# A change to a kernel

A Trainium2 kernel in raw Bass. Each change is traced through the code before it is run; then its result is given, and at the end why.

## The inputs

From the reference program:

~~~python
kernel_name = 'mk_perceiver_d2_seqx_r8_9d4441'
~~~

The reference program's inputs, by name, type and shape:

~~~text
x: float32 [128, 32, 128]
ctx_1024: float32 [128, 257, 128]
L0_xattn_Wk: float32 [128, 128]
L0_xattn_Wv: float32 [128, 128]
L0_xattn_bv: float32 [128]
L0_xattn_Wq: float32 [128, 128]
L0_xattn_bq: float32 [128]
L0_xattn_Wo: float32 [128, 128]
L0_xattn_bo: float32 [128]
L0_attn_Wq: float32 [128, 128]
L0_attn_bq: float32 [128]
L0_attn_Wk: float32 [128, 128]
L0_attn_bk: float32 [128]
L0_attn_Wv: float32 [128, 128]
L0_attn_bv: float32 [128]
L0_attn_Wpos: float32 [128, 128]
L0_attn_Wf: float32 [128, 128]
L0_attn_bf: float32 [128]
L0_attn_u: float32 [16, 8]
L0_attn_v: float32 [16, 8]
L0_attn_gamma: float32 [128]
L0_attn_beta: float32 [128]
L0_ffn_Wg: float32 [128, 8]
L0_ffn_alpha: float32 [8]
L0_ffn_ln_w: float32 [8, 128]
L0_ffn_ln_b: float32 [8, 128]
L0_ffn_fc1_w: float32 [8, 128, 512]
L0_ffn_fc1_b: float32 [8, 512]
L0_ffn_fc2_w: float32 [8, 512, 128]
L0_ffn_fc2_b: float32 [8, 128]
L1_xattn_Wq: float32 [128, 128]
L1_xattn_Wk: float32 [128, 128]
L1_xattn_Wv: float32 [128, 128]
L1_xattn_Wo: float32 [128, 128]
L1_xattn_bo: float32 [128]
L1_attn_w_q: float32 [128, 128]
L1_attn_w_k: float32 [128, 32]
L1_attn_w_v: float32 [128, 32]
L1_attn_w_o: float32 [128, 128]
L1_attn_norm_w: float32 [128]
L1_ffn_router_w: float32 [8, 128]
L1_ffn_w1: float32 [8, 128, 512]
L1_ffn_w2: float32 [8, 512, 128]
~~~

## The kernel

This version passes the check below. Parts that the changes do not touch are left out, as marked.

~~~python
from contextlib import ExitStack
import numpy as np
import concourse.bass as bass
from concourse import mybir
from concourse.alu_op_type import AluOpType as ALU
F32 = mybir.dt.float32
I32 = mybir.dt.int32
U32 = mybir.dt.uint32
ACT = mybir.ActivationFunctionType
AX = mybir.AxisListType
DS = bass.ds
P = 128
D = 128
SEQS, LEN = 128, 32
CTX = 257
B4 = P // LEN
TILES = SEQS // B4
HALF = TILES // 2
H, HD = 16, 8
G, H4 = 4, 4
KC = 86
CHUNKS = ((0, 86), (86, 86), (172, 85))
# ... lines 23 to 85 left out
class Tile:
    def __init__(self, step, p, stage, halves=HALF, unroll=2):
        self.half, self.par, self.unroll = step + (p - stage) // unroll, (p - stage) % unroll, unroll
        self.two = self.par % 2
        self.known = isinstance(step, int)
        self.live = not self.known or 0 <= self.half < halves
# ... lines 92 to 94 left out
    def cols(self, width=P):
        return DS(self.n * width, width) if not self.known else slice(self.n * width, (self.n + 1) * width)
    def nth(self, each=1):
        return (self.n + 1) * each
    def nth_of_pair(self, each=1):
        return (self.half + 1) * each
    def past(self, back=1):
        return not self.known or self.n >= back
# ... lines 103 to 106 left out
    def before(self, back=1, each=1):
        return (self.n + 1 - back) * each
def over_tiles(eng, stages, work, halves=HALF, unroll=2):
    if unroll > 2:
        halves = halves * 2 // unroll
    lag = -(-stages // unroll)
    first = lag + 1
    for step in range(first):
        for p in range(unroll):
            work(lambda s, a=step, b=p: Tile(a, b, s, halves, unroll))
    with eng.Fori(first, halves) as step:
        for p in range(unroll):
            work(lambda s, a=step, b=p: Tile(a, b, s, halves, unroll))
    for step in range(halves, halves + lag):
        for p in range(unroll):
            work(lambda s, a=step, b=p: Tile(a, b, s, halves, unroll))
def each_step(count, work):
    for n in range(count):
        work(n, lambda stage: Tile(n // 2, n % 2, stage))
class Tail:
    def __init__(self, m, name, forms, scratch=None):
        self.m, self.forms = m, forms
        self.bnst, self.mv, self.rstd = scratch or (m.bnst, m.mv, m.rstd)
        self.x_new = m.sem(name + "_x_new")
        self.stats_done = m.sem(name + "_stats_done")
        self.mv_ready = m.sem(name + "_mv_ready")
        self.kept = m.sem(name + "_mv_kept")
        self.pool_step = m.sem(name + "_norm_step")
        self.steps = 1 + 3 * len(forms)
        self.group_steps = 3 + 3 * len(forms)
    def dve(self, dve, t):
# ... lines 138 to 140 left out
        nc.vector.bn_stats(self.bnst[:, t.par, :], m.X[:, t.cols()]).then_inc(self.stats_done, 1)
# ... lines 142 to 172 left out
    def keep(self, dve, t):
# ... lines 174 to 176 left out
        nc.vector.bn_stats(self.bnst[:, t.par, :], m.X[:, t.cols()]).then_inc(self.stats_done, 1)
# ... lines 178 to 197 left out
    def pool(self, pool, t):
# ... lines 199 to 204 left out
        for out, a, b in self.forms:
            r = self.rstd[:, 0:1]
            for n, (dst, x, y, op) in enumerate(((r, mv[:, 1:2], a, ALU.mult), (r, r, b, ALU.add),
                                                 (out[:, t.cols(1)], r, C_POW, ALU.pow))):
# ... lines 209 to 211 left out
        nc.gpsimd.tensor_tensor(m.MEAN[:, t.cols(1)], mv[:, 0:1], m.const[:, C_ONES:C_ONES + 1],
                                ALU.mult).then_inc(self.pool_step, 1)
def normed(m, out, t, factor):
    return m.nc.vector.tensor_scalar(out, m.X[:, t.cols()], m.MEAN[:, t.cols(1)], factor[:, t.cols(1)],
                                     ALU.subtract, ALU.mult)
class Chip:
# ... lines 218 to 223 stand in the diff
    x_in = [m.sem("x_in_a"), m.sem("x_in_b")]
# ... lines 225 to 231 stand in the diff
    ones_row = c[0:1, C_ONES:C_ONES + P]
    ws = m.w
    with nc.Block() as block:
        @block.sync
        def _(sp):
            for n in range(2):
                sp.dma_start(m.X[:, n * 2048:(n + 1) * 2048].rearrange("p (t d) -> p t d", d=D),
# ... lines 239 to 247 stand in the diff
            mm = nc.tensor.matmul
            one = dict(start=True, stop=True)
            mm(m.ps[0][:, 0:D], ws["Wq0"][:, :], ws["Wk0"][:, :], **one)
            mm(m.ps[0][:, D:D + 1], ws["Wk0"][:, :], m.cols[:, m.c_bq0:m.c_bq0 + 1], **one)
            mm(m.ps[1][:, 0:D], ws["Wv0"][:, :], ws["Wo0T"][:, :], **one).then_inc(folded, 1)
            bias = [("bv0", "Wo0T", 0), ("bv_a", "Wf", 1), (None, None, 2)]
            for n, (vec, wt, row) in enumerate(bias):
                dst = m.ps[2 + n][:, 0:D]
                if vec:
                    k = m.colidx[vec]
                    mm(dst, m.cols[:, k:k + 1].broadcast_to([D, P]), ws[wt][:, :], start=True, stop=False)
                mm(dst, ones_row, m.rows[0:1, row * D:(row + 1) * D], start=not vec, stop=True).then_inc(folded, 1)
# ... lines 260 to 263 left out
        def _(dve):
# ... lines 265 to 267 left out
            nc.vector.tensor_copy(m.last_values[:, :], m.ps[6][:, 0:D]).then_inc(last_done, 1)
# ... lines 269 to 274 left out
            for n, dst in enumerate((m.b0, m.bA, m.bX)):
# ... lines 276 to 280 left out
                    [P, H4, G, LEN]), ALU.mult).then_inc(evac, 1)
            for k, (a, b) in enumerate(((m.colidx["bq_a"], m.colidx["u"]), (m.colidx["bq_a"], m.colidx["v"]))):
                nc.vector.tensor_tensor(m.bqu[:, k:k + 1], m.cols[:, a:a + 1], m.cols[:, b:b + 1],
                                        ALU.add).then_inc(evac, 1)
# ... lines 285 to 298 stand in the diff
    ps = m.ps
# ... lines 300 to 314 stand in the diff
            elif a.past():
                pe.wait_ge(s[read_a], a.before())
            if b.live and b.past():
# ... lines 318 to 343 stand in the diff
                if t.live:
                    pe.wait_ge(s["probs"], t.nth())
                    if t.past():
                        pe.wait_ge(s["pT"], t.before())
                    for c, (k0, rows) in enumerate(CHUNKS):
                        last = nc.tensor.transpose(ps[5][:rows, c * P:(c + 1) * P], prob[:, t.par, k0:k0 + rows], ident)
                    last.then_inc(s["pT_ps"], 1)
                t = at(6)
                if t.live:
                    pe.wait_ge(s["oT"], t.nth())
                    if t.past():
                        pe.wait_ge(tail.x_new, t.before())
                    nc.tensor.matmul(ps[7][:, 0:D], oT[:, t.par, :], m.N0[:, :], start=True, stop=True).then_inc(s["y_ps"], 1)
                t, t2 = at(1), at(9)
                if t.live or t2.live:
                    bank_read(pe, t, t2, "q", "q2")
# ... lines 360 to 362 left out
                if t2.live:
                    pe.wait_ge(s["z2T"], t2.nth())
                    nc.tensor.matmul(ps[2][:, P:2 * P], m.w["Wq_a"][:, :], z2T[:, t2.par, :],
                                     start=True, stop=True).then_inc(s["q2_ps"], 1)
                t = at(5)
                if t.live:
# ... lines 369 to 374 stand in the diff
                    bank_read(pe, t, t2, "zT", "z2T")
                if t.live:
                    pe.wait_ge(s["z"], t.nth())
                    nc.tensor.transpose(ps[0][:, 0:P], z[:, t.par, :], ident).then_inc(s["zT_ps"], 1)
                if t2.live:
                    pe.wait_ge(s["z2"], t2.nth())
                    nc.tensor.transpose(ps[0][:, P:2 * P], z2[:, t2.par, :], ident).then_inc(s["z2T_ps"], 1)
# ... lines 382 to 401 stand in the diff
                if t.live:
                    act.wait_ge(s["q_ps"], t.nth())
                    if t.past(2):
                        act.wait_ge(s["scores"], t.before(2))
                    nc.scalar.activation(qT[:, t.par, :], ps[2][:, 0:P], ACT.Identity, scale=s0,
                                         bias=m.c0[:, 0:1]).then_inc(s["q"], 1)
                if t2.live:
                    nc.scalar.activation(m.QV[:, t2.cols()], ps[2][:, P:2 * P], ACT.Identity,
                                         bias=m.bqu[:, 1:2]).then_inc(s["q2"], 1)
                t = at(2)
                if t.live:
                    act.wait_ge(s["maxed"], t.nth())
                    if t.past(2):
                        act.wait_ge(s["pT_ps"], t.before(2))
                        act.wait_ge(s["recip"], t.before(2))
                    nc.scalar.activation(prob[:, t.par, :], ps[3 + t.par][:, 0:CTX], ACT.Exp,
# ... lines 418 to 420 left out
                if t2.live:
                    act.wait_ge(s["z2T_ps"], t2.nth())
                if t.live:
# ... lines 424 to 426 left out
                    nc.scalar.activation(zT[:, t.par, :], ps[0][:, 0:P], ACT.Copy).then_inc(s["zT"], 1)
                if t2.live:
                    if t2.past(2):
                        act.wait_ge(s["q2_ps"], t2.before(2))
                    nc.scalar.activation(z2T[:, t2.par, :], ps[0][:, P:2 * P], ACT.Identity,
                                         scale=m.cols[:, gamma:gamma + 1],
                                         bias=m.cols[:, beta:beta + 1]).then_inc(s["z2T"], 1)
                t = at(5)
                if t.live:
# ... lines 436 to 438 left out
                    nc.scalar.activation(oT[:, t.par, :], ps[1][:, 0:P], ACT.Copy).then_inc(s["oT"], 1)
                t = at(4)
                if t.live:
                    act.wait_ge(s["o_ps"], t.nth())
                    act.wait_ge(s["recip"], t.nth())
                    if t.past(2):
# ... lines 445 to 454 stand in the diff
                        dve.wait_ge(s["zT_ps"], t.before(2))
                    normed(m, z[:, t.par, :], t, m.RZ).then_inc(s["z"], 1)
                t = at(2)
                if t.live:
                    dve.wait_ge(s["scores"], t.nth())
                    if t.past(2):
                        dve.wait_ge(s["probs"], t.before(2))
                    nc.vector.tensor_reduce(nmax[:, t.par:t.par + 1], ps[3 + t.par][:, 0:CTX], AX.X, ALU.max,
                                            negate=True).then_inc(s["maxed"], 1)
                t = at(3)
                if t.live:
                    dve.wait_ge(s["pT_ps"], t.nth())
                    if t.past(2):
                        dve.wait_ge(s["o_ps"], t.before(2))
                    nc.vector.tensor_copy(pT[:85, t.par, 2, :], ps[5][:85, 2 * P:3 * P])
                    nc.vector.tensor_copy(pT[:KC, t.par, 0:2, :], ps[5][:KC, 0:2 * P]).then_inc(s["pT"], 1)
                    if t.past(2):
                        dve.wait_ge(s["o"], t.before(2))
                    nc.vector.reciprocal(recip[:, t.par:t.par + 1], total[:, t.par:t.par + 1]).then_inc(s["recip"], 1)
                t = at(6)
                if t.live:
                    dve.wait_ge(s["y_ps"], t.nth())
                    dve.wait_ge(s["xb"], t.nth())
                    nc.vector.tensor_tensor(m.X[:, t.cols()], ps[7][:, 0:D], xb[:, t.par, :],
                                            ALU.add).then_inc(tail.x_new, 1)
                    tail.dve(dve, t)
                t = at(7)
                if t.live:
                    dve.wait_ge(tail.pool_step, t.nth(tail.steps))
# ... lines 484 to 493 stand in the diff
                        pool.wait_ge(tail.x_new, t.before(2))
                    nc.gpsimd.tensor_tensor(xb[:, t.par, :], m.X[:, t.cols()], m.b0[:, :], ALU.add).then_inc(s["xb"], 1)
# ... lines 496 to 508 stand in the diff
    moved_a = m.sem("p3_moved_a")
    with ExitStack() as own, nc.Block() as block:
        rows = own.enter_context(nc.sbuf_tensor("p3_rows", [P, 4, H * LEN], F32))
        @block.tensor
        def _(pe):
            for i in range(LEN):
# ... lines 515 to 517 left out
                last = nc.tensor.matmul(bank[:, :, 0:i + 1], m.QV[:, i::LEN], m.ptab[:, :, LEN - i:LEN + 1],
                                        start=True, stop=(i == LEN - 1))
                if i < LEN - 1:
                    last = nc.tensor.matmul(bank[:, :, i + 1:LEN], m.QV[:, i + 1::LEN], m.ptab[:, :, 0:LEN - 1 - i],
                                            start=False, stop=True)
                last.then_inc(done, 1)
        @block.vector
        def _(dve):
            for i in range(0, LEN, 2):
# ... lines 527 to 529 left out
                nc.vector.tensor_copy(rows[:, i % 4, :], ps[i % 8][:, :]).then_inc(moved, 1)
        @block.scalar
        def _(act):
            for i in range(1, LEN, 2):
# ... lines 534 to 536 left out
                nc.scalar.activation(rows[:, i % 4, :], ps[i % 8][:, :], ACT.Copy).then_inc(moved_a, 1)
        @block.sync
        def _(sp):
            for i in range(LEN):
                sp.wait_ge(moved_a if i % 2 else moved, i // 2 + 1)
                sp.dma_start(m.bd_dram[:, :, i, :], rows[:, i % 4, :].rearrange(
# ... lines 543 to 545 left out
class Routing:
    GROUP = 4
    READY = 8
    AFTER = 16
    TOP = 12
    def __init__(self, m, name, layer, sb, own, tail, turned_ps, logit_ps, rank_ps, o_ps, zT_ps):
# ... lines 552 to 555 left out
        self.o_done, self.zT_done = o_ps, zT_ps
        self.s = {n: m.sem(name + "_" + n) for n in (
            "loaded", "z", "zT_ps", "zT", "logit_ps", "logits", "rev", "top", "sum", "carry", "rank_ps", "ranked", "prod",
            "slotf", "slot", "dest", "pad", "x", "count_ps", "step", "exp", "mapped", "gaps", "pads")}
        self.scattered = m.sem(name + "_scattered")
        part = lambda n, shape, dt=F32: own.enter_context(nc.sbuf_tensor(name + "_" + n, shape, dt))
# ... lines 562 to 569 left out
        self.both, self.pairs, self.sums = (part(n, [P, 2, 2 + T, E]) for n in ("both", "pairs", "sums"))
# ... lines 571 to 578 left out
        self.full, self.before = part("full", [P, E, TILES]), part("before", [P, E, E])
# ... lines 580 to 595 left out
    def sp_gaps(self, sp):
        m, s = self.m, self.s
        sp.wait_ge(s["gaps"], 1)
        for e in range(E):
            n = sp.value_load(self.count_i[0:1, e:e + 1], min_val=0, max_val=TOKENS)
            sp.dma_start(m.xs_dram[DS(n + e * REGION, P), :], self.pad[:, e, :]).then_inc(s["mapped"], 16)
# ... lines 602 to 627 left out
    def pe_turn(self, pe, n):
        m, s = self.m, self.s
        g, j = self.group_at(n, 2, 2)
        if g is not None:
# ... lines 632 to 634 left out
            for i in range(2):
                t = 2 * pair + i
                pe.wait_ge(s["z"], t + 1)
                last = m.nc.tensor.transpose(self.turned_ps[:, i * P:(i + 1) * P], self.z[:, t % self.GROUP, :],
                                             m.const[:, C_ID:C_ID + P])
            last.then_inc(s["zT_ps"], 1)
    def pe_logits(self, pe, n):
        m, s = self.m, self.s
        g, j = self.group_at(n, 3, 2)
        if g is not None:
# ... lines 645 to 650 left out
            for i in range(2):
                col = (2 * j + i) * E
                last = m.nc.tensor.matmul(self.logit_ps[:, col:col + E], self.zT[:, pair % 2, i * P:(i + 1) * P],
# ... lines 654 to 763 left out
        l, r, eq, at = self.logits[:, :, :], self.rest[:, :, :], self.same[:, :, :], self.spot[:, :]
# ... lines 765 to 786 left out
        r, eq, at = self.rest[:, :, :], self.same[:, :, :], self.spot[:, :]
        one, two = self.most[:, :, 0], self.most[:, :, 1]
        first, second = self.hots[:, g * T:(g + 1) * T, 0, :], self.hots[:, g * T:(g + 1) * T, 1, :]
        both, pairs, sums = self.both[:, now], self.pairs[:, now], self.sums[:, now]
# ... lines 791 to 837 left out
        count_i, full, before, job = self.count_i, self.full, self.before, self.job
# ... lines 839 to 895 left out
def self_attention(m, name, relative):
    nc, ps, c = m.nc, m.ps, m.const
# ... lines 898 to 903 left out
    ident = c[:, C_ID:C_ID + P]
    col = lambda n: m.cols[:, m.colidx[n]:m.colidx[n] + 1]
    scale = float(D if relative else HD) ** -0.5
    STEPS = TILES + Routing.AFTER
    quad = m.quad[:, :].rearrange("p (g n) -> p g n", g=G)
    zT_ps, oT_ps = ps[4][:, 0:P], ps[4][:, P:2 * P]
    q_ps, k_ps, q2_ps = ps[5][:, 0:P], ps[5][:, P:2 * P], ps[5][:, 2 * P:3 * P]
    v_ps, o_ps = ps[6], ps[7]
    y_ps = quad[:, 0, P:2 * P]
    FOLDS = range(16, 16 + E)
    with ExitStack() as own, nc.Block() as block:
        sb = lambda n, shape: own.enter_context(nc.sbuf_tensor(name + "_" + n, shape, F32))
# ... lines 916 to 921 left out
        mx, recip = sb("mx", [P, 2, H]), sb("recip", [P, 2, H])
        o, oT, xb, zres = (sb(n, [P, 2, P]) for n in ("o", "oT", "xb", "zres"))
# ... lines 924 to 937 left out
        def _(sp):
            by_rows = m.bd_dram.rearrange("s h i n -> s (h i) n")
            def work(n, at):
                t = at(2)
                if t.live:
                    if t.past(2):
                        sp.wait_ge(s["summed"], t.before(2))
                    sp.dma_start(bd[:, t.par, :].rearrange("p (b n) -> p b n", b=B4),
                                 by_rows[t.cols(B4)].rearrange("b p n -> p b n")).then_inc(bd_in[t.par], 16)
                    if 1 <= t.n <= E:
                        load_expert(m, sp, 0, t.n - 1, s["experts_in"])
                    if t.n == 1:
                        for dst, src in ((m.ln_w, "ln_wT"), (m.ln_b, "ln_bT"), (m.b1, "b1_T")):
                            sp.dma_start(dst[:, :], m.a[src]).then_inc(s["experts_in"], 16)
                    if t.n == E + 1:
                        sp.dma_start(m.bias[:, :].rearrange("p (e f) -> p e f", e=E)[:, :, 0:D],
                                     m.a["b2"].rearrange("p (e d) -> p e d", e=E)).then_inc(s["experts_in"], 16)
# ... lines 955 to 960 left out
        def _(pe):
            mm = nc.tensor.matmul
            def work(n, at):
                t = at(3)
                if t.live:
# ... lines 966 to 971 left out
                    for b in range(B4):
                        for g in range(G):
                            rows, keys = slice(32 * g, 32 * g + 32), slice(b * LEN, (b + 1) * LEN)
                            last = mm(quad[:, g, keys], q_all[rows, t.par, b], kT[rows, t.par, keys],
# ... lines 976 to 993 left out
                if t.live:
                    if t.past():
                        pe.wait_ge(s["v"], t.before(1, H4))
                    for b in range(B4):
                        last = mm(v_ps[:, b * D:(b + 1) * D], zT4[:, t.par, b], wv, start=True, stop=True)
# ... lines 999 to 1017 left out
                if relative and n in FOLDS:
                    e = FOLDS.index(n)
                    pe.wait_ge(s["experts_in"], 16 * (2 * E + 4))
                    for k in range(e * FC, (e + 1) * FC):
                        last = mm(bias_ps[:, k:k + 1], m.w1[:, k * P:(k + 1) * P], m.ln_b[:, e:e + 1],
# ... lines 1023 to 1026 left out
                if t.live:
                    pe.wait_ge(s["pT"], t.nth())
                    pe.wait_ge(s["v"], t.nth(H4))
                    for b in range(B4):
                        for g in range(G):
                            w, n = H4 * (HD + 1), b * G + g
                            last = mm(o_ps[b * LEN:(b + 1) * LEN, g * w:(g + 1) * w],
# ... lines 1034 to 1039 left out
        def _(act):
            def work(n, at):
# ... lines 1042 to 1075 left out
                if t.live:
# ... lines 1077 to 1080 left out
                    for h in range(H4):
                        rows = slice(h * LEN, (h + 1) * LEN)
# ... lines 1083 to 1095 left out
        def _(dve):
# ... lines 1097 to 1108 left out
            def work(n, at):
# ... lines 1110 to 1184 left out
        def _(pool):
            def work(n, at):
                routing.pool_tail(pool, n)
                routing.pool_scatter(pool, n, 0)
                t = at(3)
                if t.live:
                    pool.wait_ge(s["maxed"], t.nth())
                    sc = by_head(score[:, t.par, :])
                    nc.gpsimd.tensor_tensor(sc, sc, mx[:, t.par, :].unsqueeze(2).broadcast_to([P, H, LEN]),
                                            ALU.subtract).then_inc(s["shifted"], 1)
                t = at(4)
                if t.live:
                    if t.past(2):
                        pool.wait_ge(tail.x_new, t.before(2))
                    if relative:
                        more = m.bA[:, :]
                    else:
                        pool.wait_ge(s["zres"], t.nth())
                        more = zres[:, t.par, :]
                    nc.gpsimd.tensor_tensor(xb[:, t.par, :], m.X[:, t.cols()], more, ALU.add).then_inc(s["xb"], 1)
                routing.pool_scatter(pool, n, 1)
# ... lines 1206 to 1208 left out
def relative_attention(m):
    self_attention(m, "p4", True)
def causal_attention(m):
    self_attention(m, "p8", False)
def cross_many_heads(m):
    nc, ps, c = m.nc, m.ps, m.const
    LAST = 2 * P
# ... lines 1216 to 1219 left out
    ctx_in = [m.sem("p6_ctx_in_a"), m.sem("p6_ctx_in_b")]
# ... lines 1221 to 1224 left out
    ident = c[:, C_ID:C_ID + P]
# ... lines 1226 to 1232 left out
    with ExitStack() as own, nc.Block() as block:
        sb = lambda n, shape: own.enter_context(nc.sbuf_tensor("p6_" + n, shape, F32))
        ctxT = sb("ctxT", [P, 2, B4, CTX])
        z, zT, oT, xb = (sb(n, [P, 2, P]) for n in ("z", "zT", "oT", "xb"))
# ... lines 1237 to 1243 left out
        halves, recip = sb("halves", [P, 2, LEN]), sb("recip", [P, LEN])
# ... lines 1245 to 1248 left out
        last_values = m.vl_dram.rearrange("(t b) (g e) -> g t b e", b=B4, g=G)
        def seq(t, b, back=0):
            return t.unit(b, back, B4)
        def past(t, b, back):
            return t.past_unit(b, back, B4)
        @block.sync
        def _(sp):
            def work(at):
                t = at(0)
                if t.live:
                    if t.past(2):
                        sp.wait_ge(joined.x_new, t.before(2))
                    sp.dma_start(y[:, t.par, :], results[t.cols(), :]).then_inc(y_in[t.par], 16)
                t = at(2)
                if t.live:
                    if t.past(2):
                        sp.wait_ge(s["kv_ps"], t.before(2, B4))
                    sp.dma_start(ctxT[:, t.par], m.ctxT_dram[:, t.cols(B4 * CTX)].rearrange(
                        "d (b k) -> d b k", k=CTX)).then_inc(ctx_in[t.par], 16)
                    if t.past(2):
                        sp.wait_ge(s["sums_ps"], t.before(2, B4))
                    for g in range(G):
                        sp.dma_start(vl[32 * g:32 * g + 1, t.par, :, g, :], last_values[g:g + 1, DS(t.n, 1)].rearrange(
                            "g a b e -> g (a b) e")).then_inc(vl_in[t.par], 16)
                    if t.known and 1 <= t.n <= E:
                        load_expert(m, sp, 1, t.n - 1, experts_in)
# ... lines 1275 to 1278 left out
        def _(pe):
            mm = nc.tensor.matmul
            def scores_turned(t, b, following):
# ... lines 1282 to 1289 left out
                for n in range(2):
                    for g in range(G):
                        rows = slice(32 * g, 32 * g + 32)
                        mm(out[g][:, n * P:(n + 1) * P], kT[rows, b, n * P:(n + 1) * P], q_all[rows, t.par, b],
                           start=True, stop=False, tile_position=(32 * g, 0))
                    for g in range(G):
                        two = slice(32 * g, 32 * g + 2)
                        last = mm(out[g][:, n * P:(n + 1) * P], second[two, :], nmT[two, b % 2, :],
# ... lines 1298 to 1306 left out
            def weigh(t, b):
# ... lines 1308 to 1325 left out
                for g in range(G):
                    last = mm(out[g], ones[:, 0:32], pS[:, b % 2, g, :],
# ... lines 1328 to 1336 left out
            def scores(t, b):
# ... lines 1338 to 1344 left out
                for g in range(G):
                    rows = slice(32 * g, 32 * g + 32)
                    last = mm(scores_in(b)[g // 2][:, g % 2, 0:CTX], q_all[rows, t.par, b], kT[rows, b, :],
                              start=True, stop=True, tile_position=(32 * g, 0))
                last.then_inc(s["scores"], 1)
            def keys_and_values(t, b):
# ... lines 1351 to 1354 left out
                for n in range(2):
                    last = mm(ps[6][:, LAST + n * P:LAST + (n + 1) * P], ctxT[:, t.par, b, n * P:(n + 1) * P],
# ... lines 1357 to 1538 left out
                        nc.gpsimd.tensor_tensor(xb[:, prev.par, :], m.X[:, prev.cols()], m.bX[:, :], ALU.add).then_inc(s["xb"], 1)
# ... lines 1540 to 1557 left out
def experts(m, name, layer):
    nc, ps = m.nc, m.ps
    s = {n: m.sem(name + "_" + n) for n in ("xT_ps", "xT", "w", "h_ps", "h", "aT", "y_ps", "y", "dest", "go")}
    SETS = 8
    FIRST, SECOND, STAGES = 1, 4, 6
# ... lines 1563 to 1566 left out
    ident = m.const[:, C_ID:C_ID + P]
    biased = layer == 0
    with ExitStack() as own, nc.Block() as block:
        sb = lambda n, shape: own.enter_context(nc.sbuf_tensor(name + "_" + n, shape, F32))
# ... lines 1571 to 1582 left out
        def _(sp):
            def work(at):
                t = at(0)
                if t.live:
                    if t.past(SETS):
                        sp.wait_ge(s["xT_ps"], t.before(SETS))
                        sp.wait_ge(s["dest"], t.before(SETS))
                    row = sp.value_load(m.job_row[0:1, t.cols(1)], min_val=0, max_val=SPARE + (E - 1) * P)
                    sp.dma_start(x[:, t.par, :], m.xs_dram[DS(row, P), :]).then_inc(x_in[t.par], 16)
            over_tiles(sp, STAGES, work, HALVES, SETS)
        @block.gpsimd
        def _(pool):
            def work(at):
                t = at(6)
                if t.live:
                    pool.wait_ge(s["y"], t.nth())
                    pool.wait_ge(s["dest"], t.nth())
                    if t.past():
                        pool.wait_ge(s["go"], t.before())
                    nc.gpsimd.tensor_tensor(tiny[:, :], m.const[:, 0:1], m.const[:, 0:1], ALU.mult).then_inc(s["go"], 1)
                    nc.gpsimd.indirect_dma_start(
                        m.ys_dram[:, :], bass.IndirectOffsetOnAxis(ap=dest[:, t.par:t.par + 1], axis=0),
                        y[:, t.par, :], None).then_inc(scattered[t.par], 16)
            over_tiles(pool, STAGES, work, HALVES, SETS)
            for sem in scattered:
                pool.wait_ge(sem, 16 * JOBS // SETS)
        @block.tensor
        def _(pe):
            held = []
            def work(at):
                p = at(0).par
                if p == 0:
                    held[:] = experts_of(mybir.EngineType.PE, at(0).half, SECOND)
                t = at(SECOND)
                if t.live:
                    pe.wait_ge(s["aT"], t.nth())
                    if t.past(2):
                        pe.wait_ge(s["y"], t.before(2))
                    for f in range(FC):
                        last = nc.tensor.matmul(ps[6 + t.two][:, 0:D], aT[:, t.two, f * P:(f + 1) * P],
                                                m.w2[:, DS(held[p] + f * D, D)], start=(f == 0), stop=(f == FC - 1))
                    last.then_inc(s["y_ps"], 1)
                t = at(1)
                if t.live:
                    pe.wait_ge(x_in[t.par], t.nth_of_pair(16))
                    if t.past(2):
                        pe.wait_ge(s["xT"], t.before(2))
                    nc.tensor.transpose(ps[t.two][:, 0:P], x[:, t.par, 0:D], ident).then_inc(s["xT_ps"], 1)
                t = at(2)
                if t.live:
                    pe.wait_ge(s["xT"], t.nth())
                    pe.wait_ge(s["w"], t.nth())
                    if t.past(2):
                        pe.wait_ge(s["h" if biased else "aT"], t.before(2))
                    for f in range(FC):
                        last = nc.tensor.matmul(ps[2 + t.two][:, f * P:(f + 1) * P], w[:, t.two, f * P:(f + 1) * P],
                                                xT[:, t.two, :], start=True, stop=True)
                    last.then_inc(s["h_ps"], 1)
            over_tiles(pe, STAGES, work, HALVES, SETS)
        @block.scalar
        def _(act):
            def work(at):
                t = at(3)
                if t.live:
                    act.wait_ge(s["h" if biased else "h_ps"], t.nth())
                    if t.past(2):
                        act.wait_ge(s["y_ps"], t.before(2))
                    nc.scalar.activation(aT[:, t.two, :], h[:, t.two, :] if biased else ps[2 + t.two][:, :],
                                         gelu).then_inc(s["aT"], 1)
                t = at(1)
                if t.live:
                    act.wait_ge(s["xT_ps"], t.nth())
                    if t.past(2):
                        act.wait_ge(s["h_ps"], t.before(2))
                    nc.scalar.activation(xT[:, t.two, :], ps[t.two][:, 0:P], ACT.Copy).then_inc(s["xT"], 1)
                    act.wait_ge(x_in[t.par], t.nth_of_pair(16))
                    if t.past(SETS):
                        act.wait_ge(scattered[t.par], t.half * 16)
                    nc.scalar.activation(dest[:, t.par:t.par + 1], x[:, t.par, D:D + 1], ACT.Copy).then_inc(s["dest"], 1)
            over_tiles(act, STAGES, work, HALVES, SETS)
        @block.vector
        def _(dve):
            held = []
            def work(at):
                p = at(0).par
                if p == 0:
                    held[:] = experts_of(mybir.EngineType.DVE, at(0).half, FIRST)
                t = at(SECOND)
                if t.live:
                    dve.wait_ge(s["y_ps"], t.nth())
                    if t.past(SETS):
                        dve.wait_ge(scattered[t.par], t.half * 16)
                    if biased:
                        nc.vector.tensor_tensor(y[:, t.par, :], ps[6 + t.two][:, 0:D], m.bias[:, DS(held[p], D)],
                                                ALU.add).then_inc(s["y"], 1)
                    else:
                        nc.vector.tensor_scalar(y[:, t.par, :], ps[6 + t.two][:, 0:D], 1.0, None,
                                                ALU.mult).then_inc(s["y"], 1)
                t = at(FIRST)
                if t.live:
                    if t.past(2):
                        dve.wait_ge(s["h_ps"], t.before(2))
                    nc.vector.tensor_scalar(w[:, t.two, :], m.w1[:, DS(held[p + SECOND - FIRST], F)], 1.0, None,
                                            ALU.mult).then_inc(s["w"], 1)
                t = at(2)
                if t.live and biased:
                    dve.wait_ge(s["h_ps"], t.nth())
                    if t.past(2):
                        dve.wait_ge(s["aT"], t.before(2))
                    by_chunk = lambda ap: ap.rearrange("p (f n) -> p f n", f=FC)
                    nc.vector.tensor_tensor(by_chunk(h[:, t.two, :]), by_chunk(ps[2 + t.two][:, :]),
                                            m.bias[:, DS(held[p + SECOND - 2] + D, FC)].unsqueeze(2).broadcast_to(
                                                [P, FC, P]), ALU.add).then_inc(s["h"], 1)
            over_tiles(dve, STAGES, work, HALVES, SETS)
def combine(m, name):
    nc = m.nc
    GROUP = 4
    added = m.sem(name + "_added")
    y_in = [m.sem(name + f"_y_in{n}") for n in range(TILES // GROUP)]
    x_new, stored = m.sem(name + "_x_new"), m.sem(name + "_stored")
    with ExitStack() as own, nc.Block() as block:
        y = own.enter_context(nc.sbuf_tensor(name + "_y", [P, TILES, TOPK * D], F32))
# ... lines 1705 to 1720 left out
        def _(dve):
            for n in range(TILES // GROUP):
                dve.wait_ge(y_in[n], 16)
                tiles = range(n * GROUP, (n + 1) * GROUP)
                for k, sem in ((0, added), (1, x_new)):
                    for t in tiles:
# ... lines 1727 to 1730 left out
                        nc.vector.scalar_tensor_tensor(x, y[:, t, k * D:(k + 1) * D], gates[:, g:g + 1], x, ALU.mult,
                                                       ALU.add).then_inc(sem, 1)
def experts_one(m):
    experts(m, "m0_experts", 0)
def experts_two(m):
    experts(m, "m1_experts", 1)
    m.end_pass()
    combine(m, "m1_combine")
def build(nc, a, out, upto=99):
    m = Chip()
    m.nc = nc
    with ExitStack() as ctx:
        in_use = []
        def sem(name):
            in_use.append(nc.alloc_semaphore(name=name))
            return in_use[-1]
        def end_pass():
# ... lines 1748 to 1754 stand in the diff
        m.ps = [m.six[:, n * 512:(n + 1) * 512] for n in range(6)]
        m.ps += [ctx.enter_context(nc.psum_tensor(f"bank{n}", [P, 512], F32)) for n in range(6, 8)]
        m.X = sb("X", [P, TILES * D])
        m.MEAN, m.RZ, m.RN = sb("MEAN", [P, TILES]), sb("RZ", [P, TILES]), sb("RN", [P, TILES])
        m.const = sb("const", [P, C_ALL])
# ... lines 1760 to 1773 left out
        m.cols, m.rows = sb("cols", [P, len(COLS)]), sb("rows", [1, 3 * D])
        m.colidx = {n: k for k, n in enumerate(COLS)}
        m.c_bq0 = m.colidx["bq0"]
        m.w = {n: sb("w_" + n, [P, w]) for n, w in WEIGHTS.items()}
        m.setup_loads = [(m.const[:, :], a["const"]), (m.cols[:, :], a["cols"]), (m.rows[:, :], a["rows"])]
        m.setup_loads += [(m.w[n][:, :], a[n]) for n in WEIGHTS]
        m.x_dram = a["x"].rearrange("(t b) i d -> t (b i) d", b=B4)
        m.ctxT_dram, m.ctxN_dram = a["ctxT"], a["ctxN"]
        m.bd_dram = nc.dram_tensor("bd_scores", [SEQS, H4, LEN, G * LEN], F32).ap()
        m.xs_dram = nc.dram_tensor("expert_inputs", [SPARE + E * P, WIDTH], F32).ap()
        m.ys_dram = nc.dram_tensor("expert_outputs", [TOPK * TOKENS + PADS * P, D], F32).ap()
        m.vl_dram = nc.dram_tensor("last_values", [SEQS, D], F32).ap()
# ... lines 1786 to 1794 stand in the diff
WEIGHTS = {"Wq0": 128, "Wk0": 128, "Wv0": 128, "Wo0T": 128, "Wq_a": 128, "Wk_a": 128, "Wv_a": 128,
           "Wpos": 128, "Wf": 128, "WqT_x": 128, "WkT_x": 128, "WvT_x": 128, "WoT_x": 128,
           "w_q": 128, "w_k": 128, "w_v": 128, "w_o": 128, "ctx_last": 128}
def lay_out(i):
    f = {k: np.asarray(v) for k, v in i.items()}
    ctx = f["ctx_1024"]
    order = np.concatenate([np.arange(c, CTX, 3) for c in range(3)])
    padded = np.concatenate([ctx, np.zeros((SEQS, 1, D), np.float32)], 1)
    a = {
        "x": f["x"],
        "ctxT": ctx[:, order].transpose(2, 0, 1).reshape(D, SEQS * CTX),
        "ctxN": padded.reshape(TILES, B4, KC, 3, D).transpose(0, 2, 1, 3, 4).reshape(TILES, KC, B4 * 3 * D),
        "ctx_last": ctx[:, order[CTX - 1]].T,
        "const": shape_constants(),
        "cols": np.stack([f["L0_xattn_bq"], f["L0_xattn_bv"], f["L0_attn_bv"], f["L0_attn_bq"], f["L0_attn_bk"],
                          f["L0_attn_u"].reshape(-1), f["L0_attn_v"].reshape(-1), f["L0_attn_gamma"],
                          f["L0_attn_beta"], f["L1_attn_norm_w"]], 1),
        "rows": np.concatenate([f["L0_xattn_bo"], f["L0_attn_bf"], f["L1_xattn_bo"]])[None],
# ... lines 1813 to 1832 left out
~~~

## The check

Each version is built for the chip and then run in the instruction-level simulator with its race detector on. The run must end, and the outputs must be finite and agree with the reference within bounds. A version can fail by a data race, a semaphore race, a deadlock, NaN or inf, wrong values, a read of memory that it has not written, or a refusal by the build. The simulator fills memory that was never written with NaN and refuses most reads of bytes that still belong to an earlier tile.

## Change 1, to the kernel above

~~~diff
--- before.py
+++ after.py
@@ -218,6 +218,11 @@
     pass
 def sinks(m, which):
     return {"z": (m.RZ, C_Z, C_Z + 1), "ln": (m.RN, C_LN, C_LN + 1), "rms": (m.RN, C_RMS, C_RMS + 1)}[which]
+RING, BY_ROWS = 4, B4 - 1
+def context_columns(m, n):
+    return m.ctxT_dram[:, n * B4 * CTX:(n + 1) * B4 * CTX].rearrange("d (b k) -> d b k", k=CTX)
+def context_rows(m, n):
+    return m.ctxN_dram[n:n + 1].rearrange("a p (b c d) -> p (a b) c d", b=B4, c=3)[:, 0:BY_ROWS]
 def setup_pass(m):
     nc = m.nc
     loaded = m.sem("weights_loaded")
@@ -225,7 +230,7 @@
     folded = m.sem("folded")
     evac = m.sem("fold_evacuated")
     zeroed = m.sem("setup_zeroed")
-    last_done, last_stored = m.sem("setup_last_values"), m.sem("setup_last_stored")
+    last_done = m.sem("setup_last_values")
     tail = Tail(m, "setup", [sinks(m, "z")])
     loads = m.setup_loads
     c = m.const
@@ -239,9 +244,10 @@
                              m.x_dram[n * 16:(n + 1) * 16].rearrange("t p d -> p t d")).then_inc(x_in[n], 16)
             for dst, src in loads:
                 sp.dma_start(dst, src).then_inc(loaded, 16)
+            for n in range(RING):
+                sp.dma_start(m.ctxT[:, n], context_columns(m, n)).then_inc(m.columns_in[n], 16)
             sp.wait_ge(last_done, 1)
-            sp.dma_start(m.vl_dram[:, :], m.last_values[:, :]).then_inc(last_stored, 16)
-            sp.wait_ge(last_stored, 16)
+            sp.dma_start(m.vl_dram[:, :], m.last_values[:, :]).then_inc(m.last_stored, 16)
         @block.tensor
         def _(pe):
             pe.wait_ge(loaded, 16 * len(loads))
@@ -285,14 +291,16 @@
         @block.gpsimd
         def _(pool):
             pool.wait_ge(loaded, 16 * len(loads))
+            for n in range(RING):
+                pool.dma_start(m.ctxN[:, n, 0:BY_ROWS], context_rows(m, n)).then_inc(m.rows_in[n], 16)
             tail.pool_all(pool)
 def cross_one_head(m):
     nc = m.nc
-    ctx_in = [m.sem("p1_ctx_in_a"), m.sem("p1_ctx_in_b")]
-    rows_in = [m.sem("p1_rows_in_a"), m.sem("p1_rows_in_b")]
+    ctxT, ctxN, columns_in, rows_in = m.ctxT, m.ctxN, m.columns_in, m.rows_in
+    m.in_use.extend(columns_in + rows_in + [m.last_stored])
     s = {n: m.sem("p1_" + n) for n in (
         "zT_ps", "zT", "q_ps", "q", "scores", "maxed", "probs", "pT_ps", "pT", "o_ps", "o", "oT_ps", "oT", "y_ps",
-        "recip", "xb", "z", "z2", "z2T_ps", "z2T", "q2_ps", "q2")}
+        "recip", "xb", "rows_ps", "rows", "z", "z2", "z2T_ps", "z2T", "q2_ps", "q2")}
     gamma, beta = m.colidx["gamma"], m.colidx["beta"]
     tail = Tail(m, "p1", [sinks(m, "ln")])
     ident = m.const[:, C_ID:C_ID + P]
@@ -300,15 +308,15 @@
     s0 = float(D) ** -0.5
     with ExitStack() as own, nc.Block() as block:
         sb = lambda n, shape: own.enter_context(nc.sbuf_tensor("p1_" + n, shape, F32))
-        ctxT = sb("ctxT", [P, 2, B4, CTX])
-        ctxN = sb("ctxN", [KC, 2, B4, 3, D])
         z, o, zT, qT, oT = sb("z", [P, 2, D]), sb("o", [P, 2, D]), sb("zT", [P, 2, P]), sb("qT", [P, 2, P]), sb("oT", [P, 2, P])
         prob = sb("prob", [P, 2, CTX])
         pT = sb("pT", [KC, 2, 3, P])
         xb = sb("xb", [P, 2, D])
         z2, z2T = sb("z2", [P, 2, D]), sb("z2T", [P, 2, P])
         nmax, total, recip = sb("nmax", [P, 2]), sb("total", [P, 4]), sb("recip", [P, 2])
-        STAGES = 9
+        STEPS = TILES + 9
+        ring = lambda t: t.n % RING
+        landed = lambda t: 16 * (t.n // RING + 1)
         def bank_read(pe, a, b, read_a, read_b):
             if a.known and not a.live:
                 pe.wait_ge(s[read_a], TILES)
@@ -318,26 +326,25 @@
                 pe.wait_ge(s[read_b], b.before())
         @block.sync
         def _(sp):
-            def work(at):
+            def work(n, at):
                 t = at(0)
-                if t.live:
-                    if t.past(2):
-                        sp.wait_ge(s["scores"], t.before(2))
-                    sp.dma_start(ctxT[:, t.par], m.ctxT_dram[:, t.cols(B4 * CTX)].rearrange(
-                        "d (b k) -> d b k", k=CTX)).then_inc(ctx_in[t.par], 16)
-            over_tiles(sp, 2, work)
+                if t.live and t.past(RING):
+                    sp.wait_ge(s["rows_ps"], t.before(RING))
+                    sp.dma_start(ctxT[:, ring(t)], context_columns(m, t.n)).then_inc(columns_in[ring(t)], 16)
+            each_step(TILES, work)
+            sp.wait_ge(m.last_stored, 16)
         @block.tensor
         def _(pe):
-            def work(at):
+            def work(n, at):
                 t = at(2)
                 if t.live:
                     pe.wait_ge(s["q"], t.nth())
-                    pe.wait_ge(ctx_in[t.par], t.nth_of_pair(16))
+                    pe.wait_ge(columns_in[ring(t)], landed(t))
                     if t.past(2):
                         pe.wait_ge(s["probs"], t.before(2))
                     for b in range(B4):
                         last = nc.tensor.matmul(ps[3 + t.par][b * LEN:(b + 1) * LEN, 0:CTX],
-                                                qT[:, t.par, b * LEN:(b + 1) * LEN], ctxT[:, t.par, b, :],
+                                                qT[:, t.par, b * LEN:(b + 1) * LEN], ctxT[:, ring(t), b, :],
                                                 start=True, stop=True, tile_position=(0, b * LEN))
                     last.then_inc(s["scores"], 1)
                 t = at(3)
@@ -369,6 +376,8 @@
                     pe.wait_ge(s["o"], t.nth())
                     if t.past():
                         pe.wait_ge(s["oT"], t.before())
+                    if at(3).live:
+                        pe.wait_ge(s["rows"], at(3).nth())
                     nc.tensor.transpose(ps[1][:, 0:P], o[:, t.par, :], ident).then_inc(s["oT_ps"], 1)
                 t, t2 = at(0), at(8)
                 if t.live or t2.live:
@@ -382,20 +391,37 @@
                 t = at(4)
                 if t.live:
                     pe.wait_ge(s["pT"], t.nth())
-                    pe.wait_ge(rows_in[t.par], t.nth_of_pair(16))
+                    pe.wait_ge(rows_in[ring(t)], landed(t))
+                    pe.wait_ge(s["rows"], t.nth())
                     if t.past():
                         pe.wait_ge(s["o"], t.before())
                     for c, (_, rows) in enumerate(CHUNKS):
                         for b in range(B4):
                             last = nc.tensor.matmul(ps[6][b * LEN:(b + 1) * LEN, 0:D],
                                                     pT[:rows, t.par, c, b * LEN:(b + 1) * LEN],
-                                                    ctxN[:rows, t.par, b, c, :], start=(c == 0), stop=(c == 2),
+                                                    ctxN[:rows, ring(t), b, c, :], start=(c == 0), stop=(c == 2),
                                                     tile_position=(0, b * LEN))
                     last.then_inc(s["o_ps"], 1)
-            over_tiles(pe, STAGES, work)
+                t = at(2)
+                if t.live:
+                    if at(5).live:
+                        pe.wait_ge(s["oT"], at(5).nth())
+                    for c, (k0, rows) in enumerate(CHUNKS):
+                        last = nc.tensor.transpose(ps[1][:rows, (c + 1) * P:(c + 2) * P],
+                                                   ctxT[:, ring(t), BY_ROWS, k0:k0 + rows], ident)
+                    last.then_inc(s["rows_ps"], 1)
+            each_step(STEPS, work)
         @block.scalar
         def _(act):
-            def work(at):
+            def work(n, at):
+                t = at(3)
+                if t.live:
+                    act.wait_ge(s["rows_ps"], t.nth())
+                    if t.past(RING):
+                        act.wait_ge(s["o_ps"], t.before(RING))
+                    nc.scalar.activation(ctxN[:85, ring(t), BY_ROWS, 2, :], ps[1][:85, 3 * P:4 * P], ACT.Copy)
+                    nc.scalar.activation(ctxN[:, ring(t), BY_ROWS, 0:2].rearrange("p c d -> p (c d)"), ps[1][:KC, P:3 * P],
+                                         ACT.Copy).then_inc(s["rows"], 1)
                 t, t2 = at(1), at(9)
                 if t2.live:
                     act.wait_ge(s["q2_ps"], t2.nth())
@@ -445,10 +471,10 @@
                         act.wait_ge(s["oT_ps"], t.before(2))
                     nc.scalar.activation(o[:, t.par, :], ps[6][:, 0:D], ACT.Copy,
                                          scale=recip[:, t.par:t.par + 1]).then_inc(s["o"], 1)
-            over_tiles(act, STAGES, work)
+            each_step(STEPS, work)
         @block.vector
         def _(dve):
-            def work(at):
+            def work(n, at):
                 t = at(0)
                 if t.live:
                     if t.past(2):
@@ -484,10 +510,10 @@
                     if t.past(2):
                         dve.wait_ge(s["z2T_ps"], t.before(2))
                     normed(m, z2[:, t.par, :], t, m.RN).then_inc(s["z2"], 1)
-            over_tiles(dve, STAGES, work)
+            each_step(STEPS, work)
         @block.gpsimd
         def _(pool):
-            def work(at):
+            def work(n, at):
                 t = at(4)
                 if t.live:
                     if t.past(2):
@@ -496,13 +522,11 @@
                 t = at(6)
                 if t.live:
                     tail.pool(pool, t)
-                t = at(2)
-                if t.live:
-                    if t.past(2):
-                        pool.wait_ge(s["o_ps"], t.before(2))
-                    pool.dma_start(ctxN[:, t.par], m.ctxN_dram[DS(t.n, 1)].rearrange(
-                        "a p (b c d) -> p (a b) c d", b=B4, c=3)).then_inc(rows_in[t.par], 16)
-            over_tiles(pool, STAGES, work)
+                t = at(1)
+                if t.live and t.past(RING):
+                    pool.wait_ge(s["o_ps"], t.before(RING))
+                    pool.dma_start(ctxN[:, ring(t), 0:BY_ROWS], context_rows(m, t.n)).then_inc(rows_in[ring(t)], 16)
+            each_step(STEPS, work)
 def relative_scores(m):
     nc, ps = m.nc, m.ps
     done, moved, stored = m.sem("p3_done"), m.sem("p3_moved"), [m.sem(f"p3_stored{n}") for n in range(4)]
@@ -1748,7 +1772,7 @@
             nc.clear_and_free_semaphores(in_use)
             in_use.clear()
             nc.all_engine_barrier()
-        m.sem, m.end_pass = sem, end_pass
+        m.sem, m.end_pass, m.in_use = sem, end_pass, in_use
         sb = lambda name, shape, dt=F32: ctx.enter_context(nc.sbuf_tensor("sb_" + name, shape, dt))
         m.six = ctx.enter_context(nc.psum_tensor("six", [P, 6 * 512], F32))
         m.quad = m.six[:, 0:4 * 512]
@@ -1786,9 +1810,17 @@
         m.last_values = sb("last_values", [SEQS, D])
         m.last_keys = sb("last_keys", [P, SEQS])
         m.out_dram = out.rearrange("(t b) i d -> t (b i) d", b=B4)
-        passes = [setup_pass, cross_one_head, relative_scores, relative_attention,
-                  experts_one, cross_many_heads, causal_attention, experts_two]
-        for f in passes[:upto]:
+        m.last_stored = nc.alloc_semaphore(name="last_values_stored")
+        m.columns_in = [nc.alloc_semaphore(name=f"columns_in_{n}") for n in range(RING)]
+        m.rows_in = [nc.alloc_semaphore(name=f"rows_in_{n}") for n in range(RING)]
+        with ExitStack() as first_two:
+            m.ctxT = first_two.enter_context(nc.sbuf_tensor("ctxT_ring", [P, RING, B4, CTX], F32))
+            m.ctxN = first_two.enter_context(nc.sbuf_tensor("ctxN_ring", [KC, RING, B4, 3, D], F32))
+            for f in (setup_pass, cross_one_head)[:upto]:
+                f(m)
+                m.end_pass()
+        passes = [relative_scores, relative_attention, experts_one, cross_many_heads, causal_attention, experts_two]
+        for f in passes[:max(0, upto - 2)]:
             f(m)
             m.end_pass()
 COLS = ("bq0", "bv0", "bv_a", "bq_a", "bk_a", "u", "v", "gamma", "beta", "norm_w")
~~~

### Trace

1. Hunks in order.
 - Helpers: `RING = 4`, `BY_ROWS = 3`, `context_columns` (slices of `ctxT_dram`), `context_rows` (sequences 0 to 2 of a tile from `ctxN_dram`).
 - `setup_pass`: `last_stored` becomes `m.last_stored` and its wait leaves the pass. SP starts four loads into `m.ctxT` (`m.columns_in[n]`), Pool four into `m.ctxN` (`m.rows_in[n]`).
 - `cross_one_head` head: the ring semaphores join `m.in_use`; new `rows_ps` and `rows`; the local two-slot `ctxT`/`ctxN` go; `STEPS = 41`, `ring`, `landed`.
 - SP: ring refill gated by `rows_ps`. 
 - PE: scores from the ring; a `rows` wait before the `oT` transpose; output matmuls from the ring; new transposes into `ps[1]` columns 128 to 511.
 - ACT: new copies from `ps[1]` into `ctxN` sequence 3.
 - DVE and Pool: unrolled; Pool refill at stage 1.
 - `build`: `m.in_use`, nine semaphores, two ring tensors around the first two passes.

2. Loop. `each_step` calls `Tile(n // 2, n % 2, stage)`. With n = 3, stage 5: half = 1 + (1-5)//2 = -1, not live. n = 4: 2 + (-5)//2 = -1, not live. n = 5: 2 + (-4)//2 = 0, live. In general the tile is n - stage, live from 0 to 31. Step 40 reaches tile 31 of stage 9, so 41 steps cover everything. SP's `TILES` steps cover stage 0, tiles 0 to 31.

3. Ring loads. `landed` for tile 0 is 16, tile 4 is 32, tile 31 (slot 3) is 16·8 = 128; slot 3 gets one setup load and seven refills, 128. Does the setup load's increment survive the end of its pass? `end_pass` clears only `in_use`, and these semaphores enter that list in `cross_one_head`. Can two loads share one semaphore in flight? Tile 4's refill waits `rows_ps >= 1`, which follows PE's wait `columns_in[0] >= 16`. The Trainium skill's section on DMA semaphore increments says that only the full 16 means the data landed, and that one semaphore per in-flight slot keeps this sound. That holds here. For rows, tile 4's load waits `o_ps >= 1`, after PE's wait on `rows_in[0]`.

4. Overwriting the rings. Tile 4 into slot 0 of `ctxT`: last readers are the scores and the `BY_ROWS` transposes of tile 0; `rows_ps` is on the last transpose and matmuls complete in order on PE. Tile 4 into `ctxN` slot 0: both Pool (sequences 0 to 2) and ACT (sequence 3) wait `o_ps` for tile 0. Closed. `last_stored` is waited by SP in `cross_one_head` before its semaphore is cleared.

5. Shapes and layout. Transpose of `ctxT[:, slot, 3, k0:k0+rows]` is [128, rows] to [rows, 128], fitting columns 128(c+1) of `ps[1]`; c = 2 ends at column 512, the bank's end. `order` places keys c, c+3, ... in chunk c, and `ctxN` is `(KC, 3)` split of the padded context, so row k of chunk c is key 3k + c in both. ACT copies 85 rows of chunk 2 and 86 of chunks 0 and 1; the matmul reads just those. Values agree. DMAs touch only SBUF and DRAM; ACT may read PSUM. SBUF per partition grows by 8224 B + 12288 B during these passes; other totals cannot be formed.

6. Bank `ps[1]` in the steady state. It now has two PE writers (`oT` transpose, columns 0 to 127; row transposes, 128 to 511) and two ACT readers. Step 10: ACT begins with rows of tile 7. PE's stage 5 is live, so before the `oT` transpose of tile 5 it waits `rows >= at(3).nth()` = 8, tile 7 copied. Later it waits `oT >= at(5).nth()` = 6, tile 5's copy read out, and then writes the rows of tile 8. Every write follows both reads. Closed for steps 5 to 33, where the row transposes end (tile 31).

7. Deadlock there? ACT's rows at step n need `rows_ps` from PE step n-1 and `o_ps` of tile n-7, made by PE at step n-3. PE's end wait on `oT` of tile n-5 needs ACT to pass q, exp and zT of step n, whose inputs PE issued earlier in that step or before. No cycle in the printed waits.

8. Bank `ps[1]` in the first steps. The waits in question are all conditional on stage 5. Is the row transpose guarded before step 5?
 - Step 2: PE transposes the rows of tile 0, `rows_ps` = 1.
 - Step 3: ACT waits `rows_ps >= 1` and copies tile 0 from `ps[1]` (two activations), then `rows` = 1.
 - Step 3, PE, stage by stage: scores of tile 1 wait `q >= 2` (ACT step 2) and the landed load; `pT` transposes wait `probs >= 1` (ACT step 2); stage 1, tile 2, waits `q >= 2` through `bank_read`; stage 5 is not live, so no `rows` wait; stage 0, tile 3, waits `zT >= 3` (ACT step 2) and `z >= 4` (DVE); stage 4 is not live, so no `rows` wait.
 - Then `if at(5).live:` is false, and PE writes the rows of tile 1 over the same columns.

9. Could another wait carry the order? Lines 360 to 362 are left out but unchanged; `rows` is a semaphore new in this change, and the only transitive way is a wait on something ACT makes after its rows copy in step 3: `q` of tile 2, `probs` of tile 1, `zT` of tile 3. PE's printed waits before the row transposes of tile 1 stop at `q` 2, `probs` 1, `zT` 3. The `q_ps` matmul of tile 2 needs `zT` of tile 2, again ACT step 2. DVE's `z` of tile 3 opens its step with `zT_ps >= 2`, a PE increment. None reaches the copy.

10. Step 4 likewise: ACT copies rows of tile 1. PE's stage 4, tile 0, waits `rows >= 1` only, which is tile 0's copy. Stage 5 is still dead, then tile 2's rows are written over tile 1's. The `probs >= 2` and `zT >= 4` waits are met by ACT's step 3, before that copy. So `rows >= 2` is unproven here too. From step 5 the guard of step 6 holds.

11. Size of the hole: at step 3 PE waits for ACT's step 2 results and ACT for `rows_ps >= 1`, ACT then going directly to its two copies and PE to a few short instructions and three transposes. The Trainium skill's PSUM page says two engines on one bank × quadrant are not arbitrated: it is a collision with wrong data. If the copy is late, `ctxN` sequence 3 of tile 0 gets tile 1's rows.

12. Weighing: rings, counts, shapes and the steady state close. The unordered PE write against the ACT read of `ps[1]`, at steps 3 and 4, stands on any schedule as a missing order, so a race detector should meet it before values are compared. A space refusal is possible but not shown. The forecast is a data race on `ps[1]`, first at tile 1's row transposes.

Verdict before the run: it fails with a data race (chance of passing: 5 in 100).

### Result

The version failed with a data race.

~~~text
PsumBankConflict: PSUM bank conflict (core 0): PE WRITE(six) and the earlier Activation READ(six) both use PSUM bank 1, partitions 0-31, and nothing orders them: the earlier instruction is Activation instruction #8 and engine PE is only synchronized with Activation instructions through #6.
Prior Instruction I-1993 : ACT Activation out=[dt.float32@ctxN_ring_set+1152:[[6144, 86], [1, 256]]] in=[dt.float32@six_set+640:[[3072, 86], [1, 256]], 0, 1, 0] func=ActivationFunctionType.Copy  update:S[p1_rows]++1
Current Instruction I-381 :  PE Matmult out=[dt.float32@six_set+640:[[3072, 86], [1, 128]]] in=[dt.float32@sb_const_set:[[1097, 128], [1, 128]], dt.float32@ctxT_ring_set+1799:[[4112, 128], [1, 86]]] start_tensor_calc=True stop_tensor_calc=True is_transpose=True tile_size=(128, 128) tile_position=(0, 0) 
~~~

## Trying a fix

Step 8 found it: offset 1152 is slot 0, sequence 3 of `ctxN`, so ACT #8 reads tile 0; 1799 is 1028 + 771, tile 1's transpose. Both use `six` at 640. PE must first wait for the preceding `rows`, which also closes step 10's case.

~~~diff
--- before.py
+++ after.py
@@ -405,4 +405,6 @@
                 t = at(2)
                 if t.live:
+                    if t.past():
+                        pe.wait_ge(s["rows"], t.before())
                     if at(5).live:
                         pe.wait_ge(s["oT"], at(5).nth())
~~~

Tile 1 now waits `rows >= 1` and tile 2 `rows >= 2`, so each row transpose follows the preceding tile's second copy. No deadlock follows: ACT makes that copy first in the same step, from `rows_ps` of PE's preceding step. From step 5 the wait repeats one already held. No count or space total changes. The remaining risk is a later fault that the early stop hid, in the ring refills or the loads crossing the pass boundary. Chance of passing: 88 in 100.

The patched version passed the check.

The pass confirms the added wait in the simulator; the patched version was not run on a chip. It cures the fault: each row transpose follows the preceding tile's copy. Given up is only the overlap of PE's row transposes with that copy in steps 3 and 4; from step 5 stage 5 already asks the same count. Moving stage 5's `rows` wait out from under `if t.live:` would by the code serve too, untested.

## Why change 1 failed

Two engines that use one PSUM bank and quadrant must be ordered, as the message demands and the Trainium skill's PSUM page states. Before the change, `ps[1]` in `cross_one_head` held just the `oT` transposes, ordered by the `oT` wait; the row transposes had no wait of their own on `rows`, the semaphore of the copy that reads them. A chip does not arbitrate: an overlap raises an error and reads wrong data. Whether this timing overlaps there was not run.

The trace in hindsight. The forecast of the trace was right, by the right cause. Step 8 decided it, and step 9's list of PE's waits (`q` 2, `probs` 1, `zT` 3) matches "through #6". One figure in step 5 is false for one of its two passes: 8224 B + 12288 B is the growth in `cross_one_head`, which had two-slot tensors before, while `setup_pass` had neither and grows by the whole rings, 16448 B + 24576 B per partition. The verdict does not rest on it. Step 9 leaned on left-out lines 360 to 362; the message confirms that nothing there orders the pair. Step 10's second gap, at step 4, is not named by the message; the printed code shows it, and the patched version closes it with `rows >= 2`. The pass also settles the doubts about space and deadlock in steps 5, 7 and 12 for the simulator's build and run.

To carry over. When a PSUM bank gains a second writer and reader in a pipeline, check the fill and drain steps by hand: a guard placed inside another stage's live branch is absent in every step in which that stage has no live tile.
